# A change to a kernel

A Trainium2 kernel in raw Bass. Each change is traced through the code before it is run; then its result is given, and at the end why.

## The inputs

From the reference program:

~~~python
kernel_name = 'mk_adj_preln_d2_adj_r2_d45499'
_drawn_inputs = setup_inputs
def setup_inputs(seed: int=0):
    np.random.seed(seed)
    _w = jnp.asarray
    def _rec_inputs():
        import jax
        import jax.numpy as jnp
        _gk = jax.random.key(seed)
        x = -8.776e-05 + 1 * jax.random.normal(jax.random.fold_in(_gk, 1), (10000, 128), jnp.float32)
        _a = jax.random.bernoulli(jax.random.fold_in(_gk, 2), 0.0016, (10000, 10000))
        _a = jnp.logical_or(_a, jnp.eye(10000, dtype=bool))
        _af = _a.astype(jnp.float32)
        _af = _af * jax.random.uniform(jax.random.fold_in(_gk, 3), (10000, 10000), jnp.float32, 0.05, 1)
        adj = _af
        return (x, adj)
    x, adj = _rec_inputs()
    def _L0_gnn_setup():
        import jax, jax.numpy as jnp
        import numpy as np
        N_USER = 10000
        N_ITEM = 10000
        HID = 128
        key = jax.random.key(seed)
        k1, k2, k3, k4, k5, k6, k7 = jax.random.split(key, 7)
        scale = 1.0 / np.sqrt(HID)
        return {'user_feat': jax.random.normal(k1, (N_USER, HID), dtype=jnp.float32), 'item_feat': jax.random.normal(k2, (N_ITEM, HID), dtype=jnp.float32), 'adj': jax.random.uniform(k3, (N_USER, N_ITEM), dtype=jnp.float32), 'W_item': jax.random.uniform(k4, (HID, HID), dtype=jnp.float32, minval=-scale, maxval=scale), 'b_item': jax.random.uniform(k5, (HID,), dtype=jnp.float32, minval=-scale, maxval=scale), 'W_user': jax.random.uniform(k6, (HID, HID), dtype=jnp.float32, minval=-scale, maxval=scale), 'b_user': jax.random.uniform(k7, (HID,), dtype=jnp.float32, minval=-scale, maxval=scale)}
    _L0_gnn_all = _L0_gnn_setup()
    _L0_gnn_in = {k: v for k, v in _L0_gnn_all.items() if k in ('item_feat', 'W_item', 'b_item', 'W_user', 'b_user')}
    del _L0_gnn_all
    def _L1_gnn_setup():
        import jax, jax.numpy as jnp
        import numpy as np
        key = jax.random.key(seed)
        k1, k2, k3, k4 = jax.random.split(key, 4)
        N, F_in, F_out = (4096, 128, 128)
        x = jax.random.normal(k1, (N, F_in), dtype=jnp.float32)
        adj = jax.random.uniform(k2, (N, N), dtype=jnp.float32)
        lim = 1.0 / np.sqrt(F_in)
        W = jax.random.uniform(k3, (F_out, F_in), dtype=jnp.float32, minval=-lim, maxval=lim)
        b = jax.random.uniform(k4, (F_out,), dtype=jnp.float32, minval=-lim, maxval=lim)
        return {'x': x, 'adj': adj, 'W': W, 'b': b}
    _L1_gnn_all = _L1_gnn_setup()
    _L1_gnn_in = {k: v for k, v in _L1_gnn_all.items() if k in ('W', 'b')}
    del _L1_gnn_all
    return {'x': x, 'adj': adj, 'L0_gnn_item_feat': _L0_gnn_in['item_feat'], 'L0_gnn_W_item': _L0_gnn_in['W_item'], 'L0_gnn_b_item': _L0_gnn_in['b_item'], 'L0_gnn_W_user': _L0_gnn_in['W_user'], 'L0_gnn_b_user': _L0_gnn_in['b_user'], 'L1_gnn_W': _L1_gnn_in['W'], 'L1_gnn_b': _L1_gnn_in['b']}
def setup_inputs(seed=0):
    import zlib
    import numpy as np
    out = dict(_drawn_inputs(seed))
    spreads = {}
    factors = {}
    for name, (base, spread) in spreads.items():
        noise = np.random.default_rng([zlib.crc32(name.encode()), seed]).standard_normal(out[name].shape)
        drawn = base * np.exp(spread * noise) if base else spread * noise
        out[name] = jnp.asarray(drawn.astype(out[name].dtype))
    for name, factor in factors.items():
        out[name] = (out[name] * factor).astype(out[name].dtype)
    return out
~~~

## The kernel

This version passes the check below. Parts that the changes do not touch are left out, as marked.

~~~python
import concourse.bass as bass
from concourse import mybir
from contextlib import ExitStack
F32 = mybir.dt.float32
F32R = mybir.dt.float32r
ALU = mybir.AluOpType
ACT = mybir.ActivationFunctionType
N = 10000
F = 128
ROWS = 125
CHUNKS = 4
BLOCK = ROWS * CHUNKS
BLOCKS = N // BLOCK
GROUP = CHUNKS * BLOCK
SECTION = 4
SECTIONS = BLOCKS // SECTION
SLOTS = 4
PER_SLOT = BLOCKS // SLOTS
SPLITS = [8, 8, 12, 12, 12]
PARTED = max(SPLITS)
LATER = range(min(SPLITS), PARTED)
WHOLE = BLOCKS - PARTED
SCRATCH = 4096
HALF = GROUP // 2
RING = 4
LN_EPS = 1e-5
def done(n):
    return n + 1
def stored(n):
    return 16 * (n + 1)
def loaded(n):
    return 16 * n
def wait_alone(eng, semaphore, value, passed):
    eng.wait_ge(semaphore, value)
    eng.sem_inc(passed, 1)
def is_split(g, section):
    return g < SPLITS[section]
def halves_until(b, section):
    return 2 * (SECTION * sum(SPLITS[:section]) + SPLITS[section] * (b - SECTION * section))
def natives_until(b, section):
    return (SECTION * (BLOCKS * section - sum(SPLITS[:section]))
            + (BLOCKS - SPLITS[section]) * (b - SECTION * section))
def tensor_lead(g, section):
    layers = 2 if g < SECTION * section else 1
    return layers * (3 if is_split(g, section) else 4) * CHUNKS - (20 if is_split(g, section) else 12)
def column_blocks(section):
    known = SECTION * section
    last = [known - 1] if section else []
    natives = [g for g in range(known, BLOCKS) if not is_split(g, section)]
    out = natives[:2]
    left = [g for g in range(BLOCKS) if g not in out + last]
    n, lead = len(left), 0
    share = sum(tensor_lead(g, section) for g in left) / n
    for i in range(n):
        best = min(left, key=lambda g: (abs(lead + tensor_lead(g, section) - share * (i + 1)), g))
        left.remove(best)
        lead += tensor_lead(best, section)
        out.append(best)
    return out + last
def second_split(v, g):
    return v > 0
def second_blocks(v):
    return list(range(BLOCKS - SECTION * (v + 1), BLOCKS))
def splits_in(v):
    return sum(second_split(v, g) for g in second_blocks(v))
def halves_before(t, v):
    return (halves_until(BLOCKS, SECTIONS - 1)
            + 2 * (SECTION * sum(splits_in(u) for u in range(v)) + splits_in(v) * (t - SECTION * v)))
def natives_before(t, v):
    natives = [SECTION * (u + 1) - splits_in(u) for u in range(v + 1)]
    return natives_until(BLOCKS, SECTIONS - 1) + SECTION * sum(natives[:v]) + natives[v] * (t - SECTION * v)
def loads_before(section_index):
    return PER_SLOT * BLOCKS + SECTION * section_index * (section_index + 1) // 2
def gnn_two_layers(nc, x, adj_t, item_t, w_item_t, b_item4, w_user_t, b_user, w_out_t, b_out4, out):
    ctx = ExitStack()
    with ctx:
        def sb(name, shape, dt=F32):
            return ctx.enter_context(nc.sbuf_tensor(name, shape, dt))
        def bank(name):
            return ctx.enter_context(nc.psum_tensor(name, [128, 512], F32))
        def sem(name):
            return ctx.enter_context(nc.semaphore(name))
        x1_dram = nc.dram_tensor("x1_dram", (BLOCKS, ROWS, CHUNKS * F), F32, kind="Internal").ap()
        part_dram = nc.dram_tensor("part_dram", (BLOCKS, F, BLOCK), F32, kind="Internal").ap()
        h_high = sb("h_high", [ROWS, PARTED * CHUNKS * F], F32R)
        h_low = sb("h_low", [ROWS, PARTED * CHUNKS * F], F32R)
        h_whole = sb("h_whole", [ROWS, WHOLE * CHUNKS * F])
        s_high = sb("s_high", [ROWS, PARTED * CHUNKS * F], F32R)
        s_low = sb("s_low", [ROWS, PARTED * CHUNKS * F], F32R)
        s_whole = sb("s_whole", [ROWS, WHOLE * CHUNKS * F])
        adj_high = [sb(f"adj_high{i}", [ROWS, HALF], F32R) for i in range(RING)]
        adj_low = [sb(f"adj_low{i}", [ROWS, HALF], F32R) for i in range(RING)]
        d_sb = sb("d_sb", [ROWS, BLOCKS * CHUNKS])
        adj_sb = [sb(f"adj{i}", [128, GROUP]) for i in range(SLOTS)]
        acc = sb("acc", [128, GROUP])
        fold = sb("fold", [128, BLOCK])
        ident = sb("ident", [128, 128])
        ones_col = sb("ones_col", [128, 1])
        minus_half = sb("minus_half", [ROWS, CHUNKS])
        wu = sb("wu", [F, F])
        wo = sb("wo", [F, F])
        bu = sb("bu", [F, 1])
        bo_all = sb("bo_all", [ROWS, CHUNKS * F])
        x_in = sb("x_in", [ROWS, CHUNKS, F])
        normed = sb("normed", [ROWS, CHUNKS, F])
        x1 = sb("x1", [ROWS, CHUNKS, F])
        turned = sb("turned", [F, BLOCK])
        r_t = sb("r_t", [F, BLOCK])
        part = sb("part", [F, BLOCK])
        w_item = fold[:, 0:F]
        ones_row = fold[0:1, F:2 * F]
        items = [adj_sb[2], adj_sb[3], acc, adj_sb[2], adj_sb[3]]
        bi_all = x1[:, :, :].rearrange("p c f -> p (c f)")
        h_tmp = [normed[:, :, :].rearrange("p c f -> p (c f)"), x_in[:, :, :].rearrange("p c f -> p (c f)")]
        b_item_row, b_out_row = h_tmp[0][0:1, :], h_tmp[1][0:1, :]
        stats = {k: sb(f"stats_{k}", [ROWS, CHUNKS, 6]) for k in "u2"}
# ... lines 117 to 120 left out
        deg0 = sb("deg0", [ROWS, CHUNKS])
        deg1 = sb("deg1", [ROWS, CHUNKS])
        dpow = sb("dpow", [ROWS, CHUNKS])
        dcur = sb("dcur", [ROWS, CHUNKS])
        z1, z2, ps_u, ps_r, ps_h, ps_s, ps_d = (bank(n) for n in ("z1", "z2", "ps_u", "ps_r", "ps_h", "ps_s", "ps_d"))
        z_banks = [z1, z2]
        consts_in = sem("consts_in")
        consts_set = sem("consts_set")
        w_item_in = sem("w_item_in")
        bias_rows_in = sem("bias_rows_in")
        ident_zero = sem("ident_zero")
        item_in = [sem(f"item_in{i}") for i in range(len(items))]
        bias_mm = sem("bias_mm")
        bias_done = sem("bias_done")
        h_mm = sem("h_mm")
        h_done = sem("h_done")
        adj_in = [sem(f"adj_in{i}") for i in range(SLOTS)]
        highs_made = sem("highs_made")
        lows_made = sem("lows_made")
        halves_used = sem("halves_used")
        natives_used = sem("natives_used")
        row_sums = sem("row_sums")
        waits_passed = sem("waits_passed")
        STAGES = ("u_stats", "u_aggr", "u_var", "u_rstd", "u_shift", "u_norm", "u_turned", "u_relu", "u_added",
                  "z1_summed", "r_relu", "r_turned", "x1_made", "l2_stats", "l2_aggr", "l2_var", "l2_rstd", "l2_shift",
                  "h2_norm", "h2_turned", "h2_relu", "sup_mm", "sup_bias", "s_scaled", "s_high", "s_made",
                  "fold_half", "fold_made", "deg_mm", "deg_zero", "deg_safe", "deg_pow", "d_cur", "d_made",
                  "part_made", "zt_made", "zt_turned", "out_made")
        STAGES_DMA = ("xu_in", "xr_in", "x1_stored", "part_stored", "part_in", "x1_in", "out_stored")
        S = {n: sem(n) for n in STAGES + STAGES_DMA}
        part_zero = sem("part_zero")
        h_sum = sem("h_sum")
        h_high_made = sem("h_high_made")
        held_high = sem("held_high")
        held_low = sem("held_low")
        block = ctx.enter_context(nc.Block())
        def first_pass(eng, body):
            cuts = sorted({0, 1, PARTED, PARTED + 1} | {SECTION * q for q in range(1, SECTIONS + 1)})
            for lo, hi in zip(cuts[:-1], cuts[1:]):
                if hi - lo == 1:
                    body(lo, lo // SECTION, lo == 0)
                else:
                    with eng.Fori(lo, hi) as b:
                        body(b, lo // SECTION, False)
        def before_is_parted(b, section):
            return b <= PARTED if isinstance(b, int) else section < PARTED // SECTION
        def later_whole(g):
            return WHOLE - len(LATER) + g - LATER[0]
        def second_pass(eng, body):
            for t in range(SECTION):
                body(t, 0, t == 0, t % 2)
            for v in range(1, SECTIONS):
                with eng.Fori(SECTION * v, SECTION * (v + 1) - 1, 2) as t:
                    body(t, v, False, 0)
                    body(t + 1, v, False, 1)
        def whole_block(features, i):
            return features[:, i * CHUNKS * F:(i + 1) * CHUNKS * F]
        def h_of(i):
            return whole_block(s_whole, later_whole(i)) if i in LATER else h_tmp[i % 2]
        def second_loads(t, v, p):
            return loads_before(v) + (v + 1) * (t - SECTION * v) + p // SLOTS
        @block.sync
        def _(sp):
            sp.dma_start(w_item, w_item_t).then_inc(w_item_in, 16)
            for i in range(3):
                sp.dma_start(items[i][:, :], item_t[i]).then_inc(item_in[i], 16)
            for dst, src in ((b_item_row, b_item4), (b_out_row, b_out4)):
                sp.dma_start(dst, src).then_inc(bias_rows_in, 16)
            for dst, src in ((wu[:, :], w_user_t), (wo[:, :], w_out_t), (bu[:, :], b_user)):
                sp.dma_start(dst, src).then_inc(consts_in, 16)
            held_back = []
            def natives_up_to(section, p):
                return sum(not is_split(g, section) for g in column_blocks(section)[:p + 1])
            def pass1(b, section, first):
                for p, g in enumerate(column_blocks(section)):
                    if not (first and p < SLOTS):
                        wait_alone(sp, row_sums, BLOCKS * b + p - SLOTS + 1, waits_passed)
                        if p >= SLOTS:
                            natives = natives_until(b, section) + natives_up_to(section, p - SLOTS)
                        else:
                            natives = natives_until(b, section) - min(
                                BLOCKS - SPLITS[q] - natives_up_to(q, BLOCKS - SLOTS + p)
                                for q in (max(section - 1, 0), section))
                        if not first or natives > 0:
                            wait_alone(sp, natives_used, natives, waits_passed)
                    if first and p in (2, 3):
                        sp.wait_ge(h_mm, SLOTS * (p - 1))
                        sp.dma_start(items[p + 1][:, :], item_t[p + 1]).then_inc(item_in[p + 1], 16)
                        held_back.append((p, g))
                        if p == 3:
                            for q, h in held_back:
                                sp.wait_ge(h_mm, SLOTS * (q + 2))
                                sp.dma_start(adj_sb[q][:, :], adj_t[b, h]).then_inc(adj_in[q], 16)
                        continue
                    sp.dma_start(adj_sb[p % SLOTS][:, :], adj_t[b, g]).then_inc(adj_in[p % SLOTS], 16)
# ... lines 216 to 237 left out
        def _(pool):
# ... lines 239 to 247 left out
            pool.wait_ge(consts_set, 4)
            def power(dst, src, wait_on, signal, k):
                pool.wait_ge(S[wait_on], done(k + 1))
                pool.tensor_tensor(dst[:, :], src[:, :], minus_half[:, :], ALU.pow).then_inc(S[signal], 1)
            def load_x(dst, src, signal):
                pool.dma_start(dst[:, :, :].rearrange("p c f -> p (c f)"), src).then_inc(S[signal], 16)
            def end_of_block(e):
                load_x(x_in, x[e], "xr_in")
                power(dpow, deg1, "deg_safe", "deg_pow", e)
                power(rstd["2"], var["2"], "l2_var", "l2_rstd", e)
            def pass1(b, section, first):
                if first:
                    pool.wait_ge(h_high_made, PARTED)
                    pool.wait_ge(h_done, BLOCKS)
                else:
                    wait_alone(pool, S["u_norm"], done(b), waits_passed)
                    wait_alone(pool, S["x1_made"], done(b - 1), waits_passed)
                load_x(x_in, x[b], "xu_in")
                power(rstd["u"], var["u"], "u_var", "u_rstd", b)
                if not first:
                    wait_alone(pool, S["u_norm"], done(b + 1), waits_passed)
                    end_of_block(b - 1)
            def pass2(t, v, first, half):
                if first:
                    wait_alone(pool, S["x1_made"], done(BLOCKS - 1), waits_passed)
                    end_of_block(BLOCKS - 1)
                    pool.wait_ge(S["x1_stored"], stored(BLOCKS))
                    pool.wait_ge(S["part_stored"], loaded(BLOCKS))
                wait_alone(pool, S["zt_made"], done(t), waits_passed)
                pool.dma_start(part[:, :], part_dram[BLOCKS - 1 - t]).then_inc(S["part_in"], 16)
                wait_alone(pool, S["out_made"], done(t), waits_passed)
                load_x(x1, x1_dram[BLOCKS - 1 - t], "x1_in")
            first_pass(pool, pass1)
            second_pass(pool, pass2)
        @block.scalar
        def _(act):
            for name in ("u_relu", "r_relu", "h2_relu", "part_made", "u_norm", "h2_norm", "s_scaled", "s_high"):
                act.sem_inc(S[name], 1)
            for name in ("x1_stored", "out_stored"):
                act.sem_inc(S[name], 16)
            act.wait_ge(part_zero, 1)
            for b in range(SECTION):
                act.dma_start(part_dram[b], part[:, :]).then_inc(S["part_stored"], 16)
            act.wait_ge(consts_in, 48)
            for i in range(PARTED):
                act.wait_ge(h_sum, i + 1)
                act.activation(whole_block(h_high, i), h_of(i), ACT.Copy).then_inc(h_high_made, 1)
            def apply_norm(src, key, prefix, k, signal):
                act.wait_ge(S[prefix + "_shift"], done(k + 1))
                for c in range(CHUNKS):
# ... lines 298 to 300 left out
            def scale_s(e, split):
                act.wait_ge(S["sup_bias"], done(e + 1))
                for c in range(CHUNKS):
                    last = act.activation(normed[:, c, :], normed[:, c, :], ACT.Copy, scale=dcur[:, c:c + 1])
                last.then_inc(S["s_scaled"], 1)
                act.wait_ge(S["s_scaled"], done(e + 1))
                to = s_high[:, bass.ts(e, CHUNKS * F)] if split else s_whole[:, bass.ts(e - PARTED, CHUNKS * F)]
                act.activation(to, normed[:, :, :].rearrange("p c f -> p (c f)"), ACT.Copy).then_inc(S["s_high"], 1)
            def round_half(m, ring, p, half):
                if not isinstance(m, int) or m >= RING:
                    act.wait_ge(halves_used, m - RING + 1)
                act.activation(adj_high[ring % RING][:, :], adj_sb[p % SLOTS][0:ROWS, half * HALF:(half + 1) * HALF],
                               ACT.Copy).then_inc(highs_made, 1)
            def store_x1(e):
                act.wait_ge(S["s_made"], done(e + 1))
                act.dma_start(x1_dram[e], x1[:, :, :].rearrange("p c f -> p (c f)")).then_inc(S["x1_stored"], 16)
            def relu_h2(e):
                act.wait_ge(S["h2_turned"], done(e + 1))
                act.activation(turned[:, :], ps_h[:, 0:BLOCK], ACT.Relu).then_inc(S["h2_relu"], 1)
            def pass1(b, section, first):
                n = 0
                for p, g in enumerate(column_blocks(section)):
                    if p == 4:
                        if not first:
                            act.wait_ge(S["s_made"], done(b - 1))
                        apply_norm(x_in, "u", "u", b, "u_norm")
                    if p == 8:
                        act.wait_ge(S["u_turned"], done(b + 1))
                        if not first:
                            act.wait_ge(S["sup_mm"], done(b - 1))
                        act.activation(turned[:, :], ps_u[:, 0:BLOCK], ACT.Relu).then_inc(S["u_relu"], 1)
                    if p == 10 and not first:
                        apply_norm(x1, "2", "l2", b - 1, "h2_norm")
                    if p == 13 and not first:
                        act.wait_ge(S["u_added"], done(b + 1))
                        relu_h2(b - 1)
                    if p == 17 and not first:
                        scale_s(b - 1, before_is_parted(b, section))
                    if p == BLOCKS - 1 and not first:
                        store_x1(b - 1)
                    if is_split(g, section):
                        act.wait_ge(adj_in[p % SLOTS], 16 * (PER_SLOT * b + p // SLOTS + 1))
                        for half in range(2):
                            round_half(halves_until(b, section) + n, n, p, half)
                            n += 1
                if section:
                    act.wait_ge(S["z1_summed"], done(b - SECTION + 1))
                else:
                    act.wait_ge(halves_used, halves_until(b + 1, section))
                    act.wait_ge(natives_used, natives_until(b + 1, section))
                act.wait_ge(S["r_turned"], done(b))
                act.activation(r_t[:, :], z1[:, 0:BLOCK], ACT.Relu, bias=bu[:, 0:1]).then_inc(S["r_relu"], 1)
                if section:
                    act.wait_ge(halves_used, halves_until(b + 1, section))
                    act.wait_ge(natives_used, natives_until(b + 1, section))
                    act.wait_ge(S["part_stored"], loaded(b))
                    act.activation(part[:, :], z2[:, 0:BLOCK], ACT.Copy).then_inc(S["part_made"], 1)
                    act.wait_ge(S["part_made"], done(b - SECTION + 1))
                    act.dma_start(part_dram[b], part[:, :]).then_inc(S["part_stored"], 16)
            def store_out(t):
                act.wait_ge(S["out_made"], done(t + 1))
                act.dma_start(out[BLOCKS - 1 - t], normed[:, :, :].rearrange("p c f -> p (c f)")).then_inc(
                    S["out_stored"], 16)
            def pass2(t, v, first, half):
                if first:
# ... lines 366 to 368 left out
                    store_x1(BLOCKS - 1)
                    act.wait_ge(halves_used, halves_until(BLOCKS, SECTIONS - 1))
                    for g in range(WHOLE):
                        act.activation(whole_block(h_high, g), whole_block(s_whole, g), ACT.Copy).then_inc(held_high, 1)
                n = 0
                for p, g in enumerate(second_blocks(v)):
                    if p == min(9, SECTION * (v + 1) - 1) and not first:
                        store_out(t - 1)
                    if second_split(v, g):
                        act.wait_ge(adj_in[p % SLOTS], 16 * (second_loads(t, v, p) + 1))
                        for h in range(2):
                            round_half(halves_before(t, v) + n, n, p, h)
                            n += 1
# ... lines 382 to 386 left out
        def _(dve):
# ... lines 388 to 391 left out
            dve.memset(part[:, :], 0.0).then_inc(part_zero, 1)
            dve.wait_ge(bias_mm, 2)
            dve.tensor_copy(bi_all, ps_u[0:ROWS, :]).then_inc(bias_done, 1)
            dve.tensor_copy(bo_all[:, :], ps_h[0:ROWS, :]).then_inc(bias_done, 1)
            dve.wait_ge(bias_done, 2)
            for i in range(BLOCKS):
                ps = (ps_s, ps_r)[i % 2]
                dve.wait_ge(h_mm, i + 1)
                if i < PARTED:
                    dve.tensor_tensor(h_of(i), ps[0:ROWS, :], bi_all, ALU.add).then_inc(h_sum, 1)
                    dve.wait_ge(h_high_made, i + 1)
                    dve.tensor_tensor(whole_block(h_low, i), h_of(i), whole_block(h_high, i).bitcast(F32),
                                      ALU.subtract).then_inc(h_done, 1)
                else:
                    dve.tensor_tensor(whole_block(h_whole, i - PARTED), ps[0:ROWS, :], bi_all, ALU.add).then_inc(
                        h_done, 1)
            def ln_stats(src, key, n):
                for c in range(CHUNKS):
                    last = dve.bn_stats(stats[key][:, c, :], src[:, c, :])
                return last
            def ln_start(src, key, prefix, k):
                ln_stats(src, key, k).then_inc(S[prefix + "_stats"], 1)
                wait_alone(dve, S[prefix + "_stats"], done(k + 1), waits_passed)
                for c in range(CHUNKS):
                    last = dve.bn_aggr(mv[key][:, c, :], stats[key][:, c, :])
# ... lines 417 to 444 left out
            def support_bias(e):
                dve.wait_ge(S["sup_mm"], done(e + 1))
                dve.tensor_tensor(normed[:, :, :].rearrange("p c f -> p (c f)"), ps_s[0:ROWS, :], bo_all[:, :],
                                  ALU.add).then_inc(S["sup_bias"], 1)
            def second_features(e, split):
                if split:
                    at = bass.ts(e, CHUNKS * F)
                    wait_alone(dve, S["s_high"], done(e + 1), waits_passed)
                    dve.tensor_tensor(s_low[:, at], normed[:, :, :].rearrange("p c f -> p (c f)"),
                                      s_high[:, at].bitcast(F32), ALU.subtract)
                dve.wait_ge(S["s_scaled"], done(e + 1))
                dve.wait_ge(S["s_high"], done(e + 1))
                for c in range(CHUNKS):
                    last = dve.scalar_tensor_tensor(out=x1[:, c, :], in0=normed[:, c, :], scalar=dcur[:, c:c + 1],
                                                    in1=x1[:, c, :], op0=ALU.mult, op1=ALU.add)
                last.then_inc(S["s_made"], 1)
            def take_low(m, ring, p, half):
                if not isinstance(m, int) or m >= RING:
                    dve.wait_ge(halves_used, m - RING + 1)
                dve.wait_ge(highs_made, m + 1)
                dve.tensor_tensor(adj_low[ring % RING][:, :], adj_sb[p % SLOTS][0:ROWS, half * HALF:(half + 1) * HALF],
                                  adj_high[ring % RING][:, :].bitcast(F32), ALU.subtract).then_inc(lows_made, 1)
            def pass1(b, section, first):
                n = 0
                for p, g in enumerate(column_blocks(section)):
                    if p == 2:
                        dve.wait_ge(S["xu_in"], loaded(b + 1))
                        ln_start(x_in, "u", "u", b)
                    if p == 3:
                        ln_shift("u", "u", b)
                    if not first:
                        if p == 5:
                            degrees(b - 1)
                        if p == 7:
                            first_residual(b - 1)
                        if p == 8:
                            scales(b - 1)
                        if p == 9:
                            ln_shift("2", "l2", b - 1)
                        if p == 16:
                            support_bias(b - 1)
                        if p == 18:
                            second_features(b - 1, before_is_parted(b, section))
                    if is_split(g, section):
                        for half in range(2):
                            take_low(halves_until(b, section) + n, n, p, half)
                            n += 1
                    dve.wait_ge(adj_in[p % SLOTS], 16 * (PER_SLOT * b + p // SLOTS + 1))
                    if p == 1:
                        if not first:
                            dve.wait_ge(S["fold_made"], done(b))
                        dve.tensor_tensor(acc[0:ROWS, :], adj_sb[0][0:ROWS, :], adj_sb[1][0:ROWS, :], ALU.add).then_inc(
                            row_sums, 2)
                    if p > 1:
                        dve.wait_ge(row_sums, BLOCKS * b + p)
                        dve.tensor_tensor(acc[0:ROWS, :], acc[0:ROWS, :], adj_sb[p % SLOTS][0:ROWS, :], ALU.add).then_inc(
                            row_sums, 1)
                dve.wait_ge(row_sums, BLOCKS * (b + 1))
                dve.tensor_tensor(acc[0:ROWS, 0:HALF], acc[0:ROWS, 0:HALF], acc[0:ROWS, HALF:], ALU.add).then_inc(S["fold_half"], 1)
                dve.wait_ge(S["fold_half"], done(b + 1))
                dve.wait_ge(S["deg_mm"], done(b))
                dve.tensor_tensor(fold[0:ROWS, :], acc[0:ROWS, 0:BLOCK], acc[0:ROWS, BLOCK:HALF], ALU.add).then_inc(
                    S["fold_made"], 1)
            def take_sum(t, v, half):
                dve.wait_ge(halves_used, halves_before(t, v))
                dve.wait_ge(natives_used, natives_before(t, v))
                dve.wait_ge(S["part_in"], loaded(t))
                dve.wait_ge(S["zt_turned"], done(t - 1))
                dve.tensor_tensor(r_t[:, :], z_banks[half][:, 0:BLOCK], part[:, :], ALU.add).then_inc(
                    S["zt_made"], 1)
            def finish(t):
                dve.wait_ge(S["out_stored"], stored(t))
                wait_alone(dve, S["zt_turned"], done(t + 1), waits_passed)
                dve.tensor_copy(dcur[:, :], d_sb[:, bass.ts(BLOCKS - 1 - t, CHUNKS)]).then_inc(S["d_cur"], 1)
                dve.wait_ge(S["d_cur"], done(BLOCKS + t + 1))
                dve.wait_ge(S["x1_in"], loaded(t + 1))
                for c in range(CHUNKS):
                    last = dve.scalar_tensor_tensor(out=normed[:, c, :], in0=ps_r[0:ROWS, c * F:(c + 1) * F],
                                                    scalar=dcur[:, c:c + 1], in1=x1[:, c, :], op0=ALU.mult,
                                                    op1=ALU.add)
                last.then_inc(S["out_made"], 1)
            def pass2(t, v, first, half):
                if first:
# ... lines 528 to 533 left out
                    for g in range(WHOLE):
                        dve.wait_ge(held_high, g + 1)
                        dve.tensor_tensor(whole_block(h_low, g), whole_block(s_whole, g),
                                          whole_block(h_high, g).bitcast(F32), ALU.subtract).then_inc(held_low, 1)
                n = 0
                for p, g in enumerate(second_blocks(v)):
                    if p == 2 and not first:
                        take_sum(t, v, 1 - half)
                    if p == min(7, SECTION * (v + 1) - 1) and not first:
                        finish(t - 1)
                    if second_split(v, g):
                        for h in range(2):
                            take_low(halves_before(t, v) + n, n, p, h)
                            n += 1
            first_pass(dve, pass1)
# ... lines 549 to 552 left out
        def _(pe):
            for name in ("u_turned", "u_added", "z1_summed", "r_turned", "h2_turned", "sup_mm", "deg_mm",
                         "zt_turned"):
                pe.sem_inc(S[name], 1)
            pe.wait_ge(bias_rows_in, 32)
            pe.wait_ge(w_item_in, 16)
            pe.wait_ge(consts_set, 4)
            for ps, row in ((ps_u, b_item_row), (ps_h, b_out_row)):
                pe.matmul(ps[0:ROWS, :], ones_row[:, 0:ROWS], row, start=True, stop=True).then_inc(bias_mm, 1)
            for i in range(BLOCKS):
                ps = (ps_s, ps_r)[i % 2]
                if i % CHUNKS == 0:
                    pe.wait_ge(item_in[i // CHUNKS], 16)
                if i >= 2:
                    pe.wait_ge(h_done, i - 1)
                for c in range(CHUNKS):
                    at = (i % CHUNKS * CHUNKS + c) * ROWS
                    last = pe.matmul(ps[0:ROWS, c * F:(c + 1) * F], items[i // CHUNKS][:, at:at + ROWS], w_item,
                                     start=True, stop=True)
                last.then_inc(h_mm, 1)
            pe.wait_ge(consts_in, 48)
            pe.wait_ge(h_done, BLOCKS)
            def tile(features, i, c):
                at = (i * CHUNKS + c) * F
                return features[:, at:at + F]
            def native_products(z, features, i, p, starts, ends):
                for c in range(CHUNKS):
                    last = pe.matmul(z[:, 0:BLOCK], tile(features, i, c),
                                     adj_sb[p % SLOTS][0:ROWS, c * BLOCK:(c + 1) * BLOCK],
                                     start=starts and c == 0, stop=ends and c == CHUNKS - 1)
                return last
            def split_products(z, high, low, i, ring, half, starts, ends):
                a_high, a_low = adj_high[ring % RING], adj_low[ring % RING]
                for j in range(CHUNKS // 2):
                    c = half * CHUNKS // 2 + j
                    at = slice(j * BLOCK, (j + 1) * BLOCK)
                    pe.matmul(z[:, 0:BLOCK], tile(high, i, c), a_high[:, at], start=starts and c == 0, stop=False)
                    pe.matmul(z[:, 0:BLOCK], tile(low, i, c), a_high[:, at], start=False, stop=False)
                    last = pe.matmul(z[:, 0:BLOCK], tile(high, i, c), a_low[:, at], start=False,
                                     stop=ends and c == CHUNKS - 1)
                return last
            def turn_rows(ps, src, signal):
                for c in range(CHUNKS):
                    last = pe.transpose(ps[:, c * ROWS:(c + 1) * ROWS], src[:, c, :], ident[0:ROWS, 0:ROWS])
                last.then_inc(S[signal], 1)
# ... lines 598 to 608 left out
            def turn_r(e):
                pe.wait_ge(S["r_relu"], done(e + 1))
                pe.wait_ge(S["x1_made"], done(e))
                turn_back(ps_r, r_t, "r_turned")
            def turn_h2(e):
                pe.wait_ge(S["h2_norm"], done(e + 1))
                pe.wait_ge(S["h2_relu"], done(e))
                turn_rows(ps_h, normed, "h2_turned")
            def support(e):
                pe.wait_ge(S["h2_relu"], done(e + 1))
                pe.wait_ge(S["sup_bias"], done(e))
                for c in range(CHUNKS):
                    last = pe.matmul(ps_s[0:ROWS, c * F:(c + 1) * F], turned[:, c * ROWS:(c + 1) * ROWS], wo[:, :],
                                     start=True, stop=True)
                last.then_inc(S["sup_mm"], 1)
            def pass1(b, section, first):
                order = column_blocks(section)
                known = SECTION * section
                both = [p for p, g in enumerate(order) if g < known]
                n = 0
                if not first:
                    pe.wait_ge(S["r_relu"], done(b))
                for p, g in enumerate(order):
                    ends = p == BLOCKS - 1
                    pe.wait_ge(adj_in[p % SLOTS], 16 * (PER_SLOT * b + p // SLOTS + 1))
                    if p in both[:1]:
                        pe.wait_ge(S["part_made"], done(b - SECTION))
                        pe.wait_ge(S["s_made"], done(known - 1))
                    if ends and section:
                        pe.wait_ge(S["s_made"], done(known))
                    if is_split(g, section):
                        for half in range(2):
                            pe.wait_ge(lows_made, halves_until(b, section) + n + 1)
                            last = split_products(z1, h_high, h_low, g, n, half, p == 0, ends)
                            if ends and half and section:
                                last.then_inc(S["z1_summed"], 1)
                            if g < known:
                                last = split_products(z2, s_high, s_low, g, n, half, p == both[0], ends)
                            last.then_inc(halves_used, 1)
                            n += 1
                    else:
                        h, i = (s_whole, later_whole(g)) if g in LATER else (h_whole, g - PARTED)
                        last = native_products(z1, h, i, p, p == 0, ends)
                        if ends and section:
                            last.then_inc(S["z1_summed"], 1)
                        if g < known:
                            last = native_products(z2, s_whole, g - PARTED, p, p == both[0], ends)
                        last.then_inc(natives_used, 1)
                    if p == 5:
                        pe.wait_ge(S["u_norm"], done(b + 1))
                        pe.wait_ge(S["u_relu"], done(b))
                        turn_rows(ps_u, normed, "u_turned")
                    if p == 9:
                        pe.wait_ge(S["u_relu"], done(b + 1))
                        pe.matmul(z1[:, 0:BLOCK], wu[:, :], turned[:, :], start=False, stop=False).then_inc(
                            S["u_added"], 1)
                    if not first:
                        if p == 1:
                            degree_sums(b - 1)
                        if p == 4:
                            turn_r(b - 1)
                        if p == 10:
                            turn_h2(b - 1)
                        if p == 14:
                            support(b - 1)
            def pass2(t, v, first, half):
# ... lines 675 to 685 left out
                for p, g in enumerate(order):
# ... lines 687 to 691 left out
                    if second_split(v, g):
                        high, low, i = (s_high, s_low, g) if g < PARTED else (h_high, h_low, g - PARTED)
                        for h in range(2):
                            pe.wait_ge(lows_made, halves_before(t, v) + n + 1)
                            split_products(z, high, low, i, n, h, starts, ends).then_inc(halves_used, 1)
                            n += 1
                    else:
                        native_products(z, s_whole, g - PARTED, p, starts, ends).then_inc(natives_used, 1)
                    if first and p == 0:
                        turn_r(BLOCKS - 1)
                    if first and p == 1:
                        turn_h2(BLOCKS - 1)
                    if not first and p == 3:
                        turn_sum(t - 1)
            def turn_sum(t):
                pe.wait_ge(S["zt_made"], done(t + 1))
                pe.wait_ge(S["out_made"], done(t))
                turn_back(ps_r, r_t, "zt_turned")
            first_pass(pe, pass1)
            second_pass(pe, pass2)
            turn_sum(BLOCKS - 1)
def build(nc, shapes):
    def dram(name, shape, kind="ExternalInput"):
        return nc.dram_tensor(name, shape, F32, kind=kind).ap()
# ... lines 716 to 718 left out
def kernel(x, adj, L0_gnn_item_feat, L0_gnn_W_item, L0_gnn_b_item, L0_gnn_W_user, L0_gnn_b_user, L1_gnn_W, L1_gnn_b):
# ... lines 720 to 722 left out
    def by_chunks(a):
        return np.ascontiguousarray(a.reshape(BLOCKS, CHUNKS, ROWS, F).transpose(0, 2, 1, 3)).reshape(
            BLOCKS, ROWS, CHUNKS * F)
# ... lines 726 to 728 left out
    arrays = {
# ... lines 730 to 734 left out
        "in_b_item": np.tile(np.asarray(L0_gnn_b_item), CHUNKS).reshape(1, CHUNKS * F),
# ... lines 736 to 738 left out
        "in_b_out": np.tile(np.asarray(L1_gnn_b), CHUNKS).reshape(1, CHUNKS * F),
# ... lines 740 to 746 left out
~~~

## The check

Each version is built for the chip and then run in the instruction-level simulator with its race detector on. The run must end, and the outputs must be finite and agree with the reference within bounds. A version can fail by a data race, a semaphore race, a deadlock, NaN or inf, wrong values, a read of memory that it has not written, or a refusal by the build. The simulator fills memory that was never written with NaN and refuses most reads of bytes that still belong to an earlier tile.

## Change 1, to the kernel above

~~~diff
--- before.py
+++ after.py
@@ -124,6 +124,7 @@
         dcur = sb("dcur", [ROWS, CHUNKS])
         z1, z2, ps_u, ps_r, ps_h, ps_s, ps_d = (bank(n) for n in ("z1", "z2", "ps_u", "ps_r", "ps_h", "ps_s", "ps_d"))
         z_banks = [z1, z2]
+        h_banks = [ps_s, ps_r, z1, z2]
         consts_in = sem("consts_in")
         consts_set = sem("consts_set")
         w_item_in = sem("w_item_in")
@@ -133,7 +134,6 @@
         bias_mm = sem("bias_mm")
         bias_done = sem("bias_done")
         h_mm = sem("h_mm")
-        h_done = sem("h_done")
         adj_in = [sem(f"adj_in{i}") for i in range(SLOTS)]
         highs_made = sem("highs_made")
         lows_made = sem("lows_made")
@@ -151,6 +151,7 @@
         part_zero = sem("part_zero")
         h_sum = sem("h_sum")
         h_high_made = sem("h_high_made")
+        h_low_made = sem("h_low_made")
         held_high = sem("held_high")
         held_low = sem("held_low")
         block = ctx.enter_context(nc.Block())
@@ -184,8 +185,6 @@
             sp.dma_start(w_item, w_item_t).then_inc(w_item_in, 16)
             for i in range(3):
                 sp.dma_start(items[i][:, :], item_t[i]).then_inc(item_in[i], 16)
-            for dst, src in ((b_item_row, b_item4), (b_out_row, b_out4)):
-                sp.dma_start(dst, src).then_inc(bias_rows_in, 16)
             for dst, src in ((wu[:, :], w_user_t), (wo[:, :], w_out_t), (bu[:, :], b_user)):
                 sp.dma_start(dst, src).then_inc(consts_in, 16)
             held_back = []
@@ -258,7 +257,7 @@
             def pass1(b, section, first):
                 if first:
                     pool.wait_ge(h_high_made, PARTED)
-                    pool.wait_ge(h_done, BLOCKS)
+                    pool.wait_ge(h_low_made, PARTED)
                 else:
                     wait_alone(pool, S["u_norm"], done(b), waits_passed)
                     wait_alone(pool, S["x1_made"], done(b - 1), waits_passed)
@@ -285,6 +284,8 @@
                 act.sem_inc(S[name], 1)
             for name in ("x1_stored", "out_stored"):
                 act.sem_inc(S[name], 16)
+            for dst, src in ((b_item_row, b_item4), (b_out_row, b_out4)):
+                act.dma_start(dst, src).then_inc(bias_rows_in, 16)
             act.wait_ge(part_zero, 1)
             for b in range(SECTION):
                 act.dma_start(part_dram[b], part[:, :]).then_inc(S["part_stored"], 16)
@@ -372,7 +373,7 @@
                         act.activation(whole_block(h_high, g), whole_block(s_whole, g), ACT.Copy).then_inc(held_high, 1)
                 n = 0
                 for p, g in enumerate(second_blocks(v)):
-                    if p == min(9, SECTION * (v + 1) - 1) and not first:
+                    if p == (9 if v > 1 else 7 if v else 3) and not first:
                         store_out(t - 1)
                     if second_split(v, g):
                         act.wait_ge(adj_in[p % SLOTS], 16 * (second_loads(t, v, p) + 1))
@@ -395,16 +396,14 @@
             dve.tensor_copy(bo_all[:, :], ps_h[0:ROWS, :]).then_inc(bias_done, 1)
             dve.wait_ge(bias_done, 2)
             for i in range(BLOCKS):
-                ps = (ps_s, ps_r)[i % 2]
+                to = h_of(i) if i < PARTED else whole_block(h_whole, i - PARTED)
                 dve.wait_ge(h_mm, i + 1)
-                if i < PARTED:
-                    dve.tensor_tensor(h_of(i), ps[0:ROWS, :], bi_all, ALU.add).then_inc(h_sum, 1)
-                    dve.wait_ge(h_high_made, i + 1)
-                    dve.tensor_tensor(whole_block(h_low, i), h_of(i), whole_block(h_high, i).bitcast(F32),
-                                      ALU.subtract).then_inc(h_done, 1)
-                else:
-                    dve.tensor_tensor(whole_block(h_whole, i - PARTED), ps[0:ROWS, :], bi_all, ALU.add).then_inc(
-                        h_done, 1)
+                dve.tensor_tensor(to, h_banks[i % 4][0:ROWS, :], bi_all, ALU.add).then_inc(h_sum, 1)
+                j = i - 1
+                if 0 <= j < PARTED:
+                    dve.wait_ge(h_high_made, j + 1)
+                    dve.tensor_tensor(whole_block(h_low, j), h_of(j), whole_block(h_high, j).bitcast(F32),
+                                      ALU.subtract).then_inc(h_low_made, 1)
             def ln_stats(src, key, n):
                 for c in range(CHUNKS):
                     last = dve.bn_stats(stats[key][:, c, :], src[:, c, :])
@@ -537,9 +536,9 @@
                                           whole_block(h_high, g).bitcast(F32), ALU.subtract).then_inc(held_low, 1)
                 n = 0
                 for p, g in enumerate(second_blocks(v)):
-                    if p == 2 and not first:
+                    if p == (2 if v else 0) and not first:
                         take_sum(t, v, 1 - half)
-                    if p == min(7, SECTION * (v + 1) - 1) and not first:
+                    if p == (7 if v else 1) and not first:
                         finish(t - 1)
                     if second_split(v, g):
                         for h in range(2):
@@ -560,18 +559,19 @@
             for ps, row in ((ps_u, b_item_row), (ps_h, b_out_row)):
                 pe.matmul(ps[0:ROWS, :], ones_row[:, 0:ROWS], row, start=True, stop=True).then_inc(bias_mm, 1)
             for i in range(BLOCKS):
-                ps = (ps_s, ps_r)[i % 2]
+                ps = h_banks[i % 4]
                 if i % CHUNKS == 0:
                     pe.wait_ge(item_in[i // CHUNKS], 16)
-                if i >= 2:
-                    pe.wait_ge(h_done, i - 1)
+                if i >= 4:
+                    pe.wait_ge(h_sum, i - 3)
                 for c in range(CHUNKS):
                     at = (i % CHUNKS * CHUNKS + c) * ROWS
                     last = pe.matmul(ps[0:ROWS, c * F:(c + 1) * F], items[i // CHUNKS][:, at:at + ROWS], w_item,
                                      start=True, stop=True)
                 last.then_inc(h_mm, 1)
             pe.wait_ge(consts_in, 48)
-            pe.wait_ge(h_done, BLOCKS)
+            pe.wait_ge(h_low_made, PARTED)
+            pe.wait_ge(h_sum, BLOCKS)
             def tile(features, i, c):
                 at = (i * CHUNKS + c) * F
                 return features[:, at:at + F]
@@ -701,7 +701,7 @@
                         turn_r(BLOCKS - 1)
                     if first and p == 1:
                         turn_h2(BLOCKS - 1)
-                    if not first and p == 3:
+                    if not first and p == min(3, SECTION * (v + 1) - 3):
                         turn_sum(t - 1)
             def turn_sum(t):
                 pe.wait_ge(S["zt_made"], done(t + 1))
~~~

### Trace

1. The hunks in order.
   - `h_banks = [ps_s, ps_r, z1, z2]` is added. The opening products now rotate over four PSUM banks instead of two.
   - `h_done` goes and `h_low_made` comes. `h_sum` now counts all 20 adds.
   - The two bias row loads move from sync to scalar. The semaphore is still `bias_rows_in`.
   - In the `first` branch of Pool's `pass1`, the second wait becomes `h_low_made` at PARTED.
   - `store_out` gets a new expression for p.
   - The vector setup loop delays each low part by one block.
   - `take_sum` and `finish` move for v = 0.
   - The tensor setup loop waits `h_sum, i - 3` for i >= 4, then both final counts.
   - `turn_sum` moves for v = 0.

2. Constants. BLOCK = 500, BLOCKS = 20, PARTED = 12, WHOLE = 8 and LATER = 8..11. `later_whole(g)` is 8 - 4 + g - 8 = g - 4, so 4..7. `h_of(i)` is `normed` for even i < 8, `x_in` for odd i < 8, and `s_whole` parts 4..7 for i = 8..11.

3. Banks on the tensor side. Blocks 0..3 write ps_s, ps_r, z1 and z2 with no wait on `h_sum`.
   - At i = 4 the bank is ps_s again. `pe.wait_ge(h_sum, i - 3)` needs 1, the add of block 0, which read ps_s.
   - At i = 11 the bank is z2, and the count is 8, the add of block 7, which used z2.
   - At i = 19 the bank is z2, and the count is 16, the add of block 15, again z2.
   - Every reuse follows its reader. The vector engine reads bank i % 4 only after `h_mm` reaches i + 1, incremented by that block's last matmul. No same-bank overlap is left.

4. Are z1 and z2 free at first use, and safe for the first pass? Bias products use ps_u and ps_h. Nothing printed touches z1 or z2 earlier. In `pass1`, the first z1 matmul has `start` true at p = 0 and c = 0. The Trainium skill's PSUM page says that such a matmul clears the bank's bits on the quadrants written and overwrites. Its output is 128 partitions, so the four quadrants that hold the old 125 rows are covered. `pe.wait_ge(h_sum, BLOCKS)` orders it after the z1 read of block 18 and the z2 read of block 19. z2 starts at `p == both[0]`. This closes.

5. The delayed vector loop.
   - i = 0: waits h_mm 1, adds into `normed`, h_sum = 1; j = -1 is skipped.
   - i = 1: waits h_mm 2, adds into `x_in`, h_sum = 2; j = 0 waits h_high_made 1, subtracts from `normed` into h_low block 0.
   - i = 2: adds into `normed`.
   - i = 8: adds into s_whole part 4, then j = 7 reads `x_in`.
   - i = 12: adds into h_whole block 0; j = 11 makes the last low part, h_low_made = 12.
   - i = 13..19: only adds. h_sum ends at 20.

   Twelve low parts are made, matching PARTED.

6. Does the add of i = 2 overwrite `normed` while scalar still reads block 0? Scalar's copy increments `h_high_made`, and the vector queue passed `wait_ge(h_high_made, 1)` at i = 1. The same holds through i = 7. Blocks 8..11 have distinct storage. Closed for scalar.

7. The same-engine case: at i = 1 the subtraction reads `normed`, and the very next vector instruction writes `normed` at i = 2. Formerly the product feeding that write had waited `h_done, i - 1`, so the read was complete by semaphore. Now block 2's product waits for nothing, and that edge is lost. The access is a read followed by a write on one queue. The Trainium skill's PSUM page gives VectorE a strict FIFO, and its vector page describes the next op as not starting until the pipe empties when it is held. Its measured stale cases are reads after writes. The older read streams ahead of the younger write at matching positions, with equal shape [125, 512], so the younger write cannot reach an element that the older op has not read. The kernel's explicit `fold_made` wait before rewriting `acc` shows a more cautious style, but does not establish a requirement. The values stay right; a detector stricter than the queue order remains a residual risk.

8. Read after write on the vector queue: the subtraction of j reads the sum of j. The chain h_sum j + 1, scalar's copy, h_high_made j + 1 orders it. It also orders the read of `h_high`.

9. Can the setup loops deadlock? Scalar needs `part_zero`, which the vector engine sets before waiting on `bias_mm`, then `consts_in` 48 from sync. Sync issues those loads before any `h_mm` wait. Tensor at i = 12 needs items[3], loaded after h_mm reaches 4. At i = 16 it needs items[4], loaded after 8. Vector at i needs scalar only through block i - 1, whose h_sum is already given. No cycle.

10. Bias rows on the scalar queue. They write row 0 of `normed` and `x_in`. Tensor waits 32, the full total of two loads, so no partial count can satisfy it. The loads precede `act.wait_ge(part_zero, 1)`, so they need no other engine. The first overwriting add comes after `bias_mm` 2. Both copies carry the same shapes as before. HWDGE serves scalar too.

11. Pool's changed wait. `load_x(x_in, x[b])` overwrites `x_in`. Its last setup readers are scalar's copy and the subtraction of block 7, both inside h_high_made 12 and h_low_made 12. Blocks 12..19 touch h_whole and `bi_all` (x1), not x_in. Dropping the wait for 20 exposes nothing here.

12. Tensor's readers after setup. h_low_made 12 covers h_low, and h_high transitively. h_sum 20 covers h_whole and the sums in s_whole. The ps_s and ps_r readers are also finished. ps_u and ps_h copies preceded the vector loop.

13. Second pass positions. `store_out`: the old min(9, 4(v+1) - 1) gives 3, 7, 9, 9, 9; the new form gives the same. For v >= 1, `take_sum` stays at 2, `finish` at 7, and `turn_sum` at min(3, 5) = 3. Only v = 0 moves: take_sum to 0, finish to 1, turn_sum to 1, all below the four positions.

14. v = 0, t = 1. Vector has no `take_low` there, so take_sum(1) then finish(0) is the same stream as before. take_sum waits for natives_before(1, 0), all products of t = 0, already issued by tensor. It also needs one part load, which pool issues at t = 0. Tensor issues p = 0 and 1 of t = 1, then turn_sum(0) waits zt_made done(1) and out_made done(0). finish(0) waits zt_turned done(1) and x1_in 16. None needs p = 2 or 3 of t = 1. t = 3 repeats with take_sum(3), turn_sum(2), finish(2): turn_sum(2) needs out_made done(2), given by finish(1) at t = 2. No cycle.

15. Bank overlap at t = 1: vector reads z1, and tensor writes z2. The next write to z1 is at t = 2, after turn_sum(0) has passed zt_made. ps_r at t = 1: turn_r(19) precedes in tensor order. Its vector reader lies in left-out lines of `pass2`, before take_sum in the same queue, so zt_made covers it. `turn_back`, the middle of `pass2` and the setup lines are partly left out, and are not guessed at.

16. Forecast. Every changed count matches, the four banks are guarded, and the moved steps keep their dependencies. The riskiest new access is the add of block i into `h_tmp[i % 2]` directly after the subtraction of i - 2 read it. Scalar's side is closed by `dve.wait_ge(h_high_made, j + 1)`, and vector's own side by queue order on a read-then-write. The expected result is a pass, with a data race there as the main alternative.

Verdict before the run: it passes the check (chance of passing: 80 in 100).

### Result

The version failed with a data race.

~~~text
RaceCondition: Single-core race (core 0)
WRITE(normed) without proper synchronization with prior op READ(normed) which is DVE instruction #6, but this WRITE is only synchronized with DVE instructions through #4.
Prior Instruction I-5859 : DVE TensorTensor wait:S[h_high_made]>=1 out=[dt.float32r@h_low_set:[[6144, 125], [1, 512]]] in=[dt.float32@normed_set:[[512, 125], [1, 512]], dt.float32@h_high_set:[[6144, 125], [1, 512]]] op=AluOpType.subtract  update:S[h_low_made]++1
Current Instruction I-5861 : DVE TensorTensor wait:S[h_mm]>=3 out=[dt.float32@normed_set:[[512, 125], [1, 512]]] in=[dt.float32@z1_set:[[512, 125], [1, 512]], dt.float32@x1_set:[[512, 125], [1, 512]]] op=AluOpType.add  update:S[h_sum]++1
~~~

## Trying a fix

Step 7 found this access but wrongly trusted queue order: I-5861 is the add of i = 2 (`h_mm` 3), and READ I-5859 is the subtraction of j = 0. The add must first wait for `h_low_made` i - 1; blocks 3 to 7 need this too.

~~~diff
--- before.py
+++ after.py
@@ -398,4 +398,6 @@
             for i in range(BLOCKS):
                 to = h_of(i) if i < PARTED else whole_block(h_whole, i - PARTED)
+                if 2 <= i < LATER[0]:
+                    dve.wait_ge(h_low_made, i - 1)
                 dve.wait_ge(h_mm, i + 1)
                 dve.tensor_tensor(to, h_banks[i % 4][0:ROWS, :], bi_all, ALU.add).then_inc(h_sum, 1)
~~~

For i = 2 to 7 the wait asks for counts 1 to 6, the subtractions of blocks 0 to 5, which last read the tile about to be written. Each was issued one iteration earlier, so no deadlock follows. Blocks 8 to 19 write storage of their own. The four banks stay in use. The remaining risk is a second race in the moved second-pass steps, whose surroundings are partly left out; their printed order holds. Chance of passing: 88 in 100.

The patched version passed the check.

The run confirms that the six waits close the reported pair and that no further fault shows in the simulator; the patched version was not run on a chip. It cures the fault in `normed` and `x_in`, and keeps the four banks and the delayed subtraction. It gives up the back-to-back issue of a subtraction and the next add for i = 2 to 7. A tensor wait on `h_low_made` before those products would serve too, but would hold the products back.

## Why change 1 failed

The rule comes from the message: to this check, queue order alone on the vector engine does not order a read with a later write of the same bytes. Before the change, tensor's `h_done, i - 1` stood before each product from block 2 on, so the add's own `h_mm` wait carried the earlier subtraction's completion back to vector. The run does not show the effect on a chip: it is the simulator's race detector that reports this pair. The stale reads measured on the Trainium skill's VectorE page are same-engine reads after writes.

The trace in hindsight. Step 7 reached the exact pair and the lost `h_done` edge, then closed it with "the younger write cannot reach an element that the older op has not read". It took strict FIFO, with matching positions, as enough to order the younger write after the older read.

It also quoted the drain for a held op without testing whether the add is held. Both instructions' operands start at partition 0. By the VectorE page's model that gives no reason to hold it, and the page says that an op not held starts earlier. The matching-position argument is plausible, but nothing that step 7 cites establishes it.

The printed code pointed the other way: `dve.wait_ge(S["fold_made"], done(b))` stands before vector rewrites `acc`, which vector itself read, the same hazard on the same queue. Step 7 saw this wait and set it aside. Computing what the add's `h_mm` wait proves, with no tensor wait on vector's adds or subtractions before i = 4, would have shown that nothing covered the subtraction.

Step 16 repeated the closure by "queue order". Step 6 is right for scalar's read, which is all that it claims. The bank counts in step 3 hold.

To carry over. When a change delays a read or swaps the semaphore that a producer waits on, check for each rewritten buffer that the writer's waits carry the completion of its last read, even when both are on the vector engine. This checker does not accept queue order there.
